# A change to a kernel

A Trainium2 kernel in Tile. Each change is traced through the code before it is run; then its result is given, and at the end why.

## The inputs

From the reference program:

~~~python
kernel_name = 'mk_conv_preact_d1_conv_nchw256_8b64b0'
def setup_inputs(seed: int = 0):
    np.random.seed(seed)
    _w = jnp.asarray
    def _rec_inputs():
        import jax
        import jax.numpy as jnp
        _gk = jax.random.key(seed)
        x = 7.22e-05 + 1 * jax.random.normal(jax.random.fold_in(_gk, 1), (32, 256, 32, 32), jnp.float32)
        return x
    x = _rec_inputs()
    def _L0_conv_setup():
        import jax, jax.numpy as jnp
        import numpy as np
        N_HEADS = 8
        EMBED_C = 256
        OUT_C = 256
        MASK_CENTER = True
        def _to_multihead(t):
            B, C, S = t.shape
            return jnp.transpose(t.reshape(B, N_HEADS, C // N_HEADS, S), (0, 1, 3, 2))
        key = jax.random.key(seed)
        ks = jax.random.split(key, 5)
        B, C, H, W = (32, 256, 32, 32)
        x = jax.random.normal(ks[0], (B, C, H, W), dtype=jnp.float32)
        s = 1.0 / np.sqrt(C)
        q_w = jax.random.normal(ks[1], (EMBED_C, C), dtype=jnp.float32) * s
        q_b = jax.random.normal(ks[2], (EMBED_C,), dtype=jnp.float32) * s
        kv_w = jax.random.normal(ks[3], (EMBED_C + OUT_C, C), dtype=jnp.float32) * s
        kv_b = jax.random.normal(ks[4], (EMBED_C + OUT_C,), dtype=jnp.float32) * s
        return {'x': x, 'q_w': q_w, 'q_b': q_b, 'kv_w': kv_w, 'kv_b': kv_b}
    _L0_conv_all = _L0_conv_setup()
    _L0_conv_in = {k: v for k, v in _L0_conv_all.items() if k in ('q_w', 'q_b', 'kv_w', 'kv_b', )}
    del _L0_conv_all
    return {
        "x": x,
        "L0_conv_q_w": _L0_conv_in["q_w"],
        "L0_conv_q_b": _L0_conv_in["q_b"],
        "L0_conv_kv_w": _L0_conv_in["kv_w"],
        "L0_conv_kv_b": _L0_conv_in["kv_b"],
    }
~~~

## The kernel

This version passes the check below. Parts that the changes do not touch are left out, as marked.

~~~python
import math
from contextlib import ExitStack
import concourse.bass as bass
import concourse.tile as tile
from concourse import mybir
from concourse.masks import make_identity
from concourse._compat import with_exitstack
F32 = mybir.dt.float32
I32 = mybir.dt.int32
AF = mybir.ActivationFunctionType
ALU = mybir.AluOpType
AX = mybir.AxisListType
ENG = mybir.EngineType
PSUM = bass.MemoryType.PSUM
P = 128
HD = 32
CPG = 8
HALF = 512
MASKED = -10000.0
LOWEST = -1.0e30
SUM_MIN = 1.0e-20
SUM_MAX = 1.0e20
HALFBANK = HALF // 2
ROW = 64
# ... lines 25 to 34 left out
):
    nc = tc.nc
    B, C, H, W = x.shape
    S = H * W
    NG = C // P
    NB = S // P
    NH = S // HALF
    BPH = HALF // P
    SCALE = 1.0 / math.sqrt(HD)
    const = ctx.enter_context(tc.tile_pool(name="const", bufs=1))
    x_in = x.rearrange("b (g p) h w -> b p g (h w)", p=P)
    x_out = out.rearrange("b (g p) h w -> b p g (h w)", p=P)
    ident = const.tile([P, P], F32, name="ident")
    make_identity(nc, ident)
    ones = const.tile([P, 1], F32, name="ones")
    nc.gpsimd.memset(ones, 1.0)
    power = const.tile([P, NG], F32, name="power")
    nc.gpsimd.memset(power, -0.5)
    pick = const.tile([P, HD], F32, name="pick")
    nc.gpsimd.memset(pick, 1.0)
    avg = const.tile([P, P // CPG, CPG], F32, name="avg")
# ... lines 56 to 59 left out
    )
    nc.gpsimd.affine_select(
        out=avg, in_=avg, pattern=[[CPG, P // CPG], [0, CPG]],
        compare_op=ALU.is_ge, fill=0.0, base=CPG - 1, channel_multiplier=-1,
    )
    avg = avg.rearrange("p a b -> p (a b)")
    in_range = const.tile([P, ROW + 1], F32, name="in_range")
    nc.gpsimd.memset(in_range, 1.0)
    eps = const.tile([P, 1], F32, name="eps")
    nc.gpsimd.memset(eps, 1e-5)
    wT = const.tile([P, NG, 3 * C], F32, name="wT")
    qk_bias = const.tile([P, 2, NG], F32, name="qk_bias")
    v_bias_col = const.tile([P, NG], F32, name="v_bias_col")
    def unshifted():
        live = {}
        bank_free = tc.alloc_semaphore("bank_free")
        xpool = tc.alloc_tile_pool(name="xpool", bufs=4)
        def load(b):
            live["x", b] = xpool.tile([P, NG, S], F32, tag="x", name=f"x_{b}")
            for g in range(NG):
                nc.sync.dma_start(out=live["x", b][:, g, :], in_=x_in[b, :, g, :])
        load(0)
        work = tc.alloc_tile_pool(name="work", bufs=2)
        qkpool = tc.alloc_tile_pool(name="qkpool", bufs=3)
        epool = tc.alloc_tile_pool(name="epool", bufs=3)
        small = tc.alloc_tile_pool(name="small", bufs=2)
        dram = tc.alloc_tile_pool(name="dram", bufs=2, space=bass.MemoryType.DRAM)
        ps_s = tc.alloc_tile_pool(name="ps_s", bufs=3, space=PSUM)
        ps_o = tc.alloc_tile_pool(name="ps_o", bufs=1, space=PSUM)
        ps_m = tc.alloc_tile_pool(name="ps_m", bufs=1, space=PSUM)
        pools = [xpool, work, qkpool, epool, small, dram, ps_s, ps_o, ps_m]
        def misc(name):
            return ps_m.tile([P, HALF], F32, tag="misc", name=name)
        def load_weights():
            for n, w in enumerate((q_w, kv_w[0:C], kv_w[C : 2 * C])):
                live["wn", n] = epool.tile([P, 4, HALFBANK], F32, tag="eh", bufs=4, name=f"wn_{n}")[:, :NG, :C]
                nc.sync.dma_start(out=live["wn", n], in_=w.rearrange("(o p) c -> p o c", p=P))
            nc.sync.dma_start(out=qk_bias[:, 0, :], in_=q_b.rearrange("(g p) -> p g", p=P))
            nc.sync.dma_start(out=qk_bias[:, 1, :], in_=kv_b[0:C].rearrange("(g p) -> p g", p=P))
            nc.sync.dma_start(out=v_bias_col, in_=kv_b[C : 2 * C].rearrange("(g p) -> p g", p=P))
        def turn_weights(n):
            wn = live["wn", n]
            pt = ps_s.tile([P, 2, HALF], F32, tag="sT", name=f"wt_{n}")
            for cc in range(NG):
                for o in range(NG):
                    nc.tensor.transpose(pt[:, cc, o * P : (o + 1) * P], wn[:, o, cc * P : (cc + 1) * P], ident)
            nc.scalar.copy(wT[:, :, n * C : (n + 1) * C], pt[:, :, :C])
        def keep_busy(n):
            pt = ps_s.tile([P, 2, HALF], F32, tag="sT", name="busy")
            for _ in range(n):
                nc.tensor.matmul(pt[:, 0, :P], lhsT=ident, rhs=ident, start=True, stop=True)
        def spare(name):
            live["turn"] = live.get("turn", -1) + 1
            if live["turn"] in (1, 3, 5):
                return ps_o.tile([P, HALF], F32, tag="acc", name=name)
            return misc(name)
        def product(out, lhsT, rhs, start=True, stop=True):
            for c in range(P // HD):
                part = slice(HD * c, HD * (c + 1))
                nc.tensor.matmul(
                    out[part], lhsT=lhsT[:, part], rhs=rhs, start=start, stop=stop, skip_group_check=True
                )
        def norm_channels(b, g):
            if g == 0:
                live["mv", b] = small.tile([P, NG, 2], F32, tag="mv", name=f"mv_{b}")
            st = small.tile([P, NH, 6], F32, tag="st", name=f"st_{b}_{g}")
            for c in range(NH):
                nc.vector.bn_stats(st[:, c, :], live["x", b][:, g, c * HALF : (c + 1) * HALF])
            nc.vector.bn_aggr(live["mv", b][:, g, :], st)
        def norm_mean(b):
            mv = live["mv", b]
            pm = misc(f"pm_{b}")
            product(pm[:, :NG], avg, mv[:, :, 0])
            mean = small.tile([P, NG], F32, tag="mean", name=f"mean_{b}")
            nc.scalar.activation(mean, pm[:, :NG], AF.Identity, scale=-1.0)
            live["minus_mean", b] = mean
        def norm_deviation(b):
            mv, minus_mean = live["mv", b], live["minus_mean", b]
            dev = small.tile([P, NG], F32, tag="dev", name=f"dev_{b}")
            nc.vector.tensor_add(dev, mv[:, :, 0], minus_mean)
            nc.vector.tensor_mul(dev, dev, dev)
            nc.vector.tensor_add(dev, dev, mv[:, :, 1])
            live["dev", b] = dev
        def norm_variance(b):
            pv = misc(f"pv_{b}")
            product(pv[:, :NG], avg, live.pop(("dev", b)))
            rstd = small.tile([P, NG], F32, tag="rstd", name=f"rstd_{b}")
            nc.scalar.activation(rstd, pv[:, :NG], AF.Identity, bias=eps)
            live["rstd", b] = rstd
        def norm_rstd(b):
            rstd = live["rstd", b]
            nc.gpsimd.tensor_tensor(rstd, rstd, power, ALU.pow)
            live["shift", b] = small.tile([P, NG], F32, tag="shift", name=f"shift_{b}")
            nc.gpsimd.tensor_tensor(live["shift", b], live["minus_mean", b], rstd, ALU.mult)
        def norm_apply(b, hf, g):
            if (hf, g) == (0, 0):
                live["xn", b] = work.tile([P, NG, S], F32, tag="xn", name=f"xn_{b}")
            cols = slice(hf * HALF, (hf + 1) * HALF)
            xn, xt = live["xn", b][:, g, cols], live["x", b][:, g, cols]
            rstd = live["rstd", b][:, g : g + 1]
            if b == 0:
                nc.vector.tensor_scalar(xn, xt, live["minus_mean", b][:, g : g + 1], rstd, ALU.add, ALU.mult)
            else:
                nc.scalar.activation(xn, xt, AF.Identity, bias=live["shift", b][:, g : g + 1], scale=rstd)
        def project_qk(b, g, n, hf):
            key = ("qk"[n], b, g)
            if hf == 0:
                live[key] = qkpool.tile([P, S], F32, tag="qk"[n], name=f"{'qk'[n]}_{b}_{g}")
# ... lines 168 to 177 left out
        def project_v(b, n):
            if n == 0:
                live["v", b] = work.tile([P, NB, C], F32, tag="v", name=f"v_{b}")
            pp = spare(f"ppv_{b}_{n}").rearrange("p (s c) -> p s c", c=C)
            for s in range(2):
                for cc in range(NG):
                    product(
                        pp[:, s, :], live["xn", b][:, cc, (2 * n + s) * P : (2 * n + s + 1) * P],
                        wT[:, cc, 2 * C : 3 * C], start=cc == 0, stop=cc == NG - 1,
                    )
            nc.scalar.copy(live["v", b][:, 2 * n : 2 * n + 2, :], pp)
        def projections(b):
            qk = [[lambda g=g, hf=hf, n=n: project_qk(b, g, n, hf) for n in range(2)] for g in range(NG) for hf in range(NH)]
            v = [lambda n=n: project_v(b, n) for n in range(NB // 2)]
            return qk[0] + v[:1] + qk[1][:1] + v[1:2] + qk[1][1:] + qk[2] + v[2:] + qk[3]
        def piece(g, hf, k, part=None):
            d = k - hf * BPH
            if d == 1:
                blocks = [(k, slice(P, HALF), slice(P, HALF)), (k + 2, slice(0, P), slice(3 * P, HALF))]
            elif d == 2:
                blocks = [(k, slice(0, HALFBANK), slice(HALFBANK, HALF))]
            elif part is not None:
                blocks = [(k, slice(0, HALFBANK), slice(part * HALFBANK, (part + 1) * HALFBANK))]
            else:
                blocks = [(k, slice(0, HALF), slice(0, HALF))]
            return g, hf, k, part, tuple(blocks)
        def scores_of(pc, pair, j, n=0):
            b, (g, hf, k, part, blocks) = pc
            rows = slice(HD * j, HD * (j + 1))
            kb, cols, of = blocks[n]
            return nc.tensor.matmul(
                pair[:, cols], lhsT=live["k", b, g][rows, kb * P : (kb + 1) * P],
                rhs=live["q", b, g][rows, hf * HALF + of.start : hf * HALF + of.stop],
                start=True, stop=True, skip_group_check=True,
            )
        def mask(pc, e):
            g, hf, k, part, blocks = pc
            if k < hf * BPH:
                return
            n = len(blocks)
            diagonal = e[:, :, : n * P].rearrange("p j (n q) -> p j n q", q=P)
            nc.gpsimd.affine_select(
                out=diagonal, in_=diagonal, pattern=[[0, 4], [0, n], [1, P]],
                compare_op=ALU.is_gt, fill=0.0, base=0, channel_multiplier=-1,
            )
            if k == 0:
                nc.gpsimd.memset(e[0:1, :, 0:1], 1.0)
        def scores(b, full, half):
            tag = "e0" if full[2] == 0 else "e"
            name = f"{b}_{full[0]}_{full[1]}_{full[2]}"
            e = epool.tile([P, 4, HALF], F32, tag=tag, bufs=4 if tag == "e0" else 3, name=f"{tag}_{name}")
            eh = epool.tile([P, 4, HALFBANK], F32, tag="eh", bufs=4, name=f"eh_{name}")
            pairs = [ps_s.tile([P, 2, HALF], F32, tag="sT", name=f"sT_{name}_{a}") for a in range(3)]
            short = pairs[2].rearrange("p bank (n q) -> p bank n q", n=2)
            first = [scores_of((b, half), short[:, j % 2, 1, :], j) for j in (2, 3)]
            for n in range(len(full[4])):
                for j in range(4):
                    scores_of((b, full), pairs[j // 2][:, j % 2, :], j, n)
            for ins in first:
                ins.then_inc(bank_free, 1)
                tc.no_tile_sem_insts.add(ins.ins.name)
            live["free"] = live.get("free", 0) + len(first)
            wait = nc.tensor.wait_ge(bank_free, live["free"])
            for ins in first:
                tc.declare_no_dep(wait.ins, ins.ins, reason="the semaphore orders them")
            for j in range(2):
                lo = scores_of((b, half), short[:, j, 0, :], j)
                for ins in first:
                    tc.declare_no_dep(lo.ins, ins.ins, reason="the semaphore orders them")
            for a in range(3):
                if a == 2:
                    exp = nc.scalar.activation(eh.rearrange("p (n bank) q -> p bank n q", n=2), short, AF.Exp)
                else:
                    nc.scalar.activation(e[:, 2 * a : 2 * a + 2, :], pairs[a], AF.Exp)
            for ins in first:
                tc.add_to_no_dep_group(f"first_{name}", ins.ins)
                tc.add_to_no_dep_group("first", ins.ins)
            tc.declare_no_dep(exp.ins, group=f"first_{name}", reason="through the last two products")
            tc.declare_fence(exp.ins, group=f"first_{name}")
            mask(full, e)
            mask(half, eh)
            live["e", b, full], live["e", b, half] = e, eh
        def values(b, pc, summed=True):
            g, hf, k, part, blocks = pc
            first, last = k == 0, k == hf * BPH + (1 if hf == 0 else 2)
            e = live.pop(("e", b, pc)) if summed else live["e", b, pc]
            if first:
                live["acc"] = ps_o.tile([P, HALF], F32, tag="acc", name=f"acc_{b}_{g}_{hf}")
                live["sum", b, g, hf] = e
            acc, total = live["acc"], live["sum", b, g, hf]
            for kb, cols, of in blocks:
                for j in range(4):
                    h = 4 * g + j
                    nc.tensor.matmul(
                        acc[HD * j : HD * (j + 1), of], lhsT=live["v", b][:, kb, h * HD : (h + 1) * HD],
                        rhs=e[:, j, cols], start=first, stop=last, skip_group_check=True,
                    )
                if not first and summed:
                    nc.vector.tensor_add(total[:, :, of], total[:, :, of], e[:, :, cols])
            if last:
                num = work.tile([P, HALF], F32, tag="num", bufs=8, name=f"num_{b}_{g}_{hf}")
                nc.scalar.copy(num, acc)
                live["num", b, NH * g + hf] = num
        def fold(b, n, rows):
            total = live["sum", b, *divmod(n, NH)]
            if (n, rows) == (1, HD):
                nc.gpsimd.drain()
            nc.gpsimd.dma_start(out=total[:rows], in_=total[rows : 2 * rows], accum_op=ALU.add)
        def stack(b, n):
            if n == 0:
                live["folded", b] = work.tile([P, 4, HALF], F32, tag="folded", bufs=1, name=f"folded_{b}")
            total = live.pop(("sum", b, *divmod(n, NH)))
            nc.sync.dma_start(out=live["folded", b][n * HD : (n + 1) * HD], in_=total[:HD])
        def sum_folded(b, heads):
            if heads.start == 0:
                live["rows", b] = small.tile([P, ROW], F32, tag="rows", name=f"rows_{b}")
            for j in heads:
                turned = small.tile([P, HALF], F32, tag="den", name=f"turned_{b}_{j}")
                nc.vector.transpose(turned, live["folded", b][:, j, :])
                nc.vector.tensor_reduce(
                    live["rows", b][:, j * HALF // HD : (j + 1) * HALF // HD],
                    turned.rearrange("p (k r) -> p k r", r=HD), AX.X, ALU.add,
                )
        def sum_keys(pd, e, cols, of, start=True, stop=True):
            for j in range(4):
                nc.tensor.matmul(
                    pd[HD * j : HD * (j + 1), of], lhsT=pick, rhs=e[:, j, cols],
                    start=start, stop=stop, skip_group_check=True,
                )
        def sum_piece(b, pc, start=False, stop=False):
            if start:
                live["pd", b] = misc(f"pd_{b}")
            e = live.pop(("e", b, pc))
            for kb, cols, of in pc[4]:
                sum_keys(live["pd", b], e, cols, of, start, stop)
        def sum_total(b):
            sum_keys(
                live["pd", b], live["sum", b, NG - 1, NH - 1], slice(0, HALF), slice(0, HALF), False, False
            )
        def sums(b, g, hf):
            n = NH * g + hf
            den = small.tile([P, HALF], F32, tag="den", name=f"den_{b}_{n}")
            if (b, n) == (B - 1, 3):
                pd = live["pd", b]
            else:
                pd = misc(f"pd_{b}_{n}")
                sum_keys(pd, live.pop(("sum", b, g, hf)), slice(0, HALF), slice(0, HALF))
            if n >= 2:
                most = small.tile([P, 1], F32, tag="most", name=f"most_{n}")
                nc.scalar.activation(den, pd, AF.Identity, accum_out=most)
                live["most", n], live["den", n] = most, pd if n == 3 else den
                return
            nc.scalar.copy(den, pd)
            if n == 0:
                live["sums", b] = dram.tile([4, 4, HALF], F32, tag="sums", name=f"sums_{b}")
            nc.sync.dma_start(out=live["sums", b][n], in_=den[::HD, :])
        def spread_rows(t):
            return t.rearrange("n j (r c) -> (n j r) c", c=ROW)
        def gather(b, ns):
            if ns.start == 0:
                live["rows", b] = small.tile([P, ROW], F32, tag="rows", name=f"rows_{b}")
            part = slice(ns.start * HD, ns.stop * HD)
            nc.sync.dma_start(out=live["rows", b][part], in_=spread_rows(live["sums", b])[part])
        def check_sums(b, ns):
            part = slice(ns.start * HD, ns.stop * HD)
            rows, ok = live["rows", b][part], in_range[part, :ROW]
            nc.vector.scalar_tensor_tensor(ok, rows, SUM_MIN, ok, ALU.is_ge, ALU.mult)
            nc.vector.scalar_tensor_tensor(ok, rows, SUM_MAX, ok, ALU.is_le, ALU.mult)
        def invert(b, ns):
            part = slice(ns.start * HD, ns.stop * HD)
            inv = small.tile([P, ROW], F32, tag="inv", name=f"inv_{b}_{ns.start}")
            nc.vector.reciprocal(inv[part], live["rows", b][part])
            live["inv", b] = dram.tile([4, 4, HALF], F32, tag="inv", name=f"inverses_{b}_{ns.start}")
            if b == B - 1:
                nc.sync.dma_start(out=spread_rows(live["inv", b])[part], in_=inv[part])
            else:
                turned = small.tile([P, ROW], F32, tag="inv_turned", name=f"inv_turned_{b}")
                nc.vector.transpose(turned, inv)
                for n in ns:
                    nc.sync.dma_start(
                        out=live["inv", b][n].rearrange("(a j) (m c) -> (j m) a c", a=2, c=HD),
                        in_=turned[n * HD : (n + 1) * HD].rearrange("p (a c) -> p a c", a=2),
                    )
            for n in ns:
                nc.sync.dma_start(
                    out=inverses(b, n),
                    in_=live["inv", b][n].unsqueeze(1).broadcast_to([4, HD, HALF]),
                )
        def inverses(b, n):
            if b < B - 1:
                live["rb", b, n] = work.tile([P, HALF], F32, tag="rb", bufs=4, name=f"rb_{b}_{n}")
            else:
                if n == 0:
                    live["rb_last"] = work.tile([P, 4, HALF], F32, tag="folded", bufs=1, name="rb_last")
                live["rb", b, n] = live["rb_last"][:, n, :]
            return live["rb", b, n]
        def finish(b, n, within=slice(0, HALF)):
            g, hf = divmod(n, NH)
            cols = slice(hf * HALF + within.start, hf * HALF + within.stop)
            num, rb, xt = live["num", b, n], live["rb", b, n][:, within], live["x", b]
            nc.vector.tensor_mul(rb, num[:, within], rb)
            nc.vector.scalar_tensor_tensor(rb, rb, v_bias_col[:, g : g + 1], xt[:, g, cols], ALU.add, ALU.add)
            if cols.start == 0:
                nc.vector.tensor_copy(rb[:, 0:1], xt[:, g, 0:1])
            nc.sync.dma_start(out=x_out[b, :, g, cols], in_=rb)
        def quotient_aside(b, n, within=slice(0, HALF)):
            g, hf = divmod(n, NH)
            cols = slice(hf * HALF + within.start, hf * HALF + within.stop)
            num, rb = live["num", b, n], live["rb", b, n][:, within]
            nc.gpsimd.tensor_tensor(rb, num[:, within], rb, ALU.mult)
            nc.gpsimd.tensor_tensor(rb, rb, live["x", b][:, g, cols], ALU.add)
        def out_aside(b, n, within=slice(0, HALF)):
            g, hf = divmod(n, NH)
            cols = slice(hf * HALF + within.start, hf * HALF + within.stop)
            rb = live["rb", b, n][:, within]
            nc.scalar.activation(rb, rb, AF.Identity, bias=v_bias_col[:, g : g + 1])
            if cols.start == 0:
                nc.scalar.copy(rb[:, 0:1], live["x", b][:, g, 0:1])
            nc.sync.dma_start(out=x_out[b, :, g, cols], in_=rb)
        def check_here(n, ok):
            least = small.tile([P, 1], F32, tag="least", name=f"least_{n}")
            junk = small.tile([P, HALF], F32, tag="den", name=f"junk_{n}")
            nc.vector.tensor_scalar(junk, live["den", n], SUM_MIN, 1.0, ALU.is_ge, ALU.min, accum_out=least)
            nc.vector.scalar_tensor_tensor(ok, live["most", n], SUM_MAX, least, ALU.is_le, ALU.mult)
        def invert_here(b, n, within):
            nc.vector.reciprocal(live["rb", b, n][:, within], live["den", n][:, within])
        def end_last(b):
            worst = const.tile([P, 1], F32, name="worst")
            ok = const.tile([P, 1], F32, name="ok")
            nc.vector.tensor_reduce(worst, in_range, AX.X, ALU.min)
            both = [slice(c * HALFBANK, (c + 1) * HALFBANK) for c in range(2)]
            inverses(b, 3)
            invert_here(b, 3, both[0])
            quotient_aside(b, 3, both[0])
            check_here(3, ok)
            invert_here(b, 3, both[1])
            pc = ps_o.tile([P, HALF], F32, tag="acc", name="pc")
            nc.tensor.matmul(pc[0:1, 0:1], lhsT=worst, rhs=ok, start=True, stop=True)
            outside = const.tile([1, 1], I32, name="outside")
            nc.vector.tensor_scalar(outside, pc[0:1, 0:1], -1.0, float(P), ALU.mult, ALU.add)
            out_aside(b, 3, both[0])
            finish(b, 3, both[1])
            return outside
        visits, products = [], []
        for g in range(NG):
            f = [[piece(g, 0, k) for k in range(3)], [piece(g, 1, k) for k in range(7)]]
# ... lines 424 to 432 left out
        N = len(visits)
        at, after = {}, {}
        def when(i, f, where=at):
            where.setdefault(i, []).append(f)
        def prepare(b, whens):
            for n, f in zip(whens, [
                lambda: norm_channels(b, 0), lambda: norm_channels(b, 1), lambda: norm_mean(b),
                lambda: norm_deviation(b), lambda: norm_variance(b), lambda: norm_rstd(b),
            ] + [lambda hf=hf, g=g: norm_apply(b, hf, g) for hf in range(NH) for g in range(NG)]):
                if n is None:
                    f()
                else:
                    when(n, f, after)
        PROJECT = (-5, -4, -3, -2, -1, 0, 1, 2, 3, 4, 5, 6)
        PREPARE = (-16, -15, -9, -9, -8, -8, -7, -6, -5, -3)
        SUMS = (3, 7, 9, 13)
        FINISH = ((N + 13, N + 13, N + 14, N + 15), (N + 9, N + 9, N + 10, N + 10))
        every = range(4)
        with tc.manual_schedule(engines={ENG.PE, ENG.Activation, ENG.DVE, ENG.Pool}):
            load_weights()
            if B > 1:
                load(1)
            junk = small.tile([P, 1], F32, tag="most", name="junk")
# ... lines 456 to 473 left out
            for n, f in zip((None, None, None, 0, 0, 0) + PROJECT[6:], units):
                if n is None:
                    f()
                else:
                    when(n, f)
            if B > 1:
                prepare(1, (None, None, 0, 1, 2, 2, 3, 4, 5, 7))
            for b in range(B):
                first, last, late = b * N, b == B - 1, b == B - 2
                if b >= 1:
                    for n, f in zip(PROJECT if not last else PROJECT[:-1] + (8,), projections(b)):
                        when(first + n, f)
                if b >= 2:
                    when(max(first - 2 * N + 6, 0), lambda b=b: load(b))
                    prepare(b, [first + n for n in PREPARE])
                for n in every:
                    v = first + (N if last and n == 3 else SUMS[n])
                    if last:
                        when(v, lambda b=b, n=n: sums(b, *divmod(n, NH)), after)
                    else:
                        when(v, lambda b=b, n=n: fold(b, n, 2 * HD), after)
                        when(v + 2, lambda b=b, n=n: fold(b, n, HD), after)
                        when(v + 4, lambda b=b, n=n: stack(b, n))
                if not last:
                    when(first + N + 6, lambda b=b: sum_folded(b, every[:2]), after)
                    when(first + N + 7, lambda b=b: sum_folded(b, every[2:]), after)
                    when(first + N + 8, lambda b=b: check_sums(b, every))
                    when(first + N + 8, lambda b=b: invert(b, every))
                    for n in every:
                        when(first + FINISH[late][n], lambda b=b, n=n: finish(b, n), at if FINISH[late][n] == N + 10 else after)
                else:
                    for n in every[:2]:
                        when(first + N - 5 + n, lambda b=b, n=n: gather(b, every[n : n + 1]))
                        when(first + N - 4 + n, lambda b=b, n=n: check_sums(b, every[n : n + 1]))
                        when(first + N - 4 + n, lambda b=b, n=n: invert(b, every[n : n + 1]))
                        when(first + N - 2 + 2 * n, lambda b=b, n=n: quotient_aside(b, n), after)
                        when(first + N - 1 + n, lambda b=b, n=n: out_aside(b, n), after)
                    when(first + N - 2, lambda b=b: check_here(2, in_range[:, ROW : ROW + 1]))
                    when(first + N - 2, lambda b=b: inverses(b, 2))
                    when(first + N - 2, lambda b=b: invert_here(b, 2, slice(0, HALF)))
                    when(first + N, lambda b=b: finish(b, 2))
            for i in range(B * N + 1):
                if i < B * N:
                    scores(i // N, *visits[i % N])
                for f in at.pop(i, ()):
                    f()
                for n, pc in enumerate(products[(i - 1) % N] if i else ()):
                    values((i - 1) // N, pc, i < B * N - 2)
                    if i == B * N:
                        sum_piece(B - 1, pc, stop=n == 1)
                        if n == 0:
                            sum_total(B - 1)
                if i == B * N - 1:
                    for n, pc in enumerate(products[N - 2] + products[N - 3]):
                        sum_piece(B - 1, pc, start=n == 0)
                for f in after.pop(i, ()):
                    f()
            assert not at and not after
            outside = end_last(B - 1)
        for p in reversed(pools):
# ... lines 534 to 538 left out
    def shifted():
        with ExitStack() as inner:
            pool = inner.enter_context(tc.tile_pool(name="g_pool", bufs=1))
            rows = inner.enter_context(tc.tile_pool(name="g_rows", bufs=2))
            ps_a = inner.enter_context(tc.tile_pool(name="g_ps_a", bufs=2, space=PSUM))
            ps_b = inner.enter_context(tc.tile_pool(name="g_ps_b", bufs=2, space=PSUM))
            ps_c = inner.enter_context(tc.tile_pool(name="g_ps_c", bufs=2, space=PSUM))
            v_bias = pool.tile([P, C], F32, name="v_bias")
            nc.sync.dma_start(out=v_bias, in_=kv_b[C : 2 * C].rearrange("(o c) -> o c", o=1).broadcast_to([P, C]))
            masked_bias = pool.tile([P, 1], F32, name="masked_bias")
            nc.gpsimd.memset(masked_bias, MASKED)
            hidden_i = pool.tile([P, NB], I32, name="hidden_i")
            nc.gpsimd.iota(hidden_i, pattern=[[-P, NB]], base=S, channel_multiplier=-1)
            hidden = pool.tile([P, NB], F32, name="hidden")
            nc.vector.tensor_copy(hidden, hidden_i)
            mask = pool.tile([P, P], F32, name="mask")
# ... lines 555 to 559 left out
            with tc.For_i(0, B, 1) as b:
                xt = pool.tile([P, NG, S], F32, name="g_x")
                nc.sync.dma_start(out=xt, in_=x_in[bass.ds(b, 1)].rearrange("o p g s -> p (o g) s"))
                mv = rows.tile([P, NG, 2], F32, name="g_mv")
                for g in range(NG):
                    st = rows.tile([P, NH, 6], F32, name="g_st")
# ... lines 566 to 568 left out
                pm = ps_c.tile([P, HALF], F32, tag="c", name="g_pm")
                nc.tensor.matmul(pm[:, :NG], lhsT=avg, rhs=mv[:, :, 0], start=True, stop=True)
                mean = rows.tile([P, NG], F32, name="g_mean")
                nc.vector.tensor_copy(mean, pm[:, :NG])
                dev = rows.tile([P, NG], F32, name="g_dev")
# ... lines 574 to 576 left out
                pv = ps_c.tile([P, HALF], F32, tag="c", name="g_pv")
                nc.tensor.matmul(pv[:, :NG], lhsT=avg, rhs=dev, start=True, stop=True)
                rstd = rows.tile([P, NG], F32, name="g_rstd")
                nc.vector.tensor_scalar_add(rstd, pv[:, :NG], 1e-5)
                nc.gpsimd.tensor_tensor(rstd, rstd, power, ALU.pow)
                xn = pool.tile([P, NG, S], F32, name="g_xn")
# ... lines 583 to 586 left out
                v = pool.tile([P, NB, C], F32, name="g_v")
                for k in range(NB):
                    pp = ps_c.tile([P, HALF], F32, tag="c", name="g_ppv")
# ... lines 590 to 595 left out
                y = pool.tile([P, NG, S], F32, name="g_y")
                for g in range(NG):
                    qk = []
                    for n in range(2):
                        t = pool.tile([P, S], F32, name=f"g_{'qk'[n]}")
                        for hf in range(NH):
                            pp = ps_c.tile([P, HALF], F32, tag="c", name="g_pp")
# ... lines 603 to 613 left out
                    for i in range(NB):
                        n_k = (i + 1) * P
                        acc = ps_c.tile([P, HALF], F32, tag="c", name="g_acc")
                        for j in range(4):
                            part = slice(HD * j, HD * (j + 1))
                            h = 4 * g + j
                            sc = ps_a.tile([P, S], F32, tag="sc", name="g_sc")
# ... lines 621 to 628 left out
                            shift = rows.tile([P, 1], F32, name="g_shift")
                            nc.vector.tensor_reduce(shift, sc[:, :n_k], AX.X, ALU.max)
                            nc.vector.tensor_scalar(shift, shift, -1.0, -MASKED, ALU.mult, ALU.min)
                            rest = rows.tile([P, 1], F32, name="g_rest")
                            nc.scalar.activation(rest, shift, AF.Exp, bias=masked_bias)
                            nc.vector.tensor_mul(rest, rest, hidden[:, i : i + 1])
                            e = rows.tile([P, S], F32, name="g_e")
                            total = rows.tile([P, 1], F32, name="g_total")
# ... lines 637 to 640 left out
                            eT = rows.tile([P, NB, P], F32, name="g_eT")
                            for k in range(i + 1):
                                pt = ps_b.tile([P, P], F32, tag="pt", name="g_pt")
# ... lines 644 to 657 left out
_INS = ["x", "L0_conv_q_w", "L0_conv_q_b", "L0_conv_kv_w", "L0_conv_kv_b"]
def kernel(**inputs):
# ... lines 660 to 666 left out
    for name in _INS:
        a = _np.ascontiguousarray(inputs[name])
        arrays[f"in_{name}_dram"] = a
        args.append(nc.dram_tensor(f"in_{name}_dram", a.shape, _mybir.dt.from_np(a.dtype), kind="ExternalInput").ap())
    shape = inputs["x"].shape
    args.append(nc.dram_tensor("out_0_dram", shape, _mybir.dt.float32, kind="ExternalOutput").ap())
# ... lines 673 to 677 left out
~~~

## The check

Each version is built for the chip and then run in the instruction-level simulator with its race detector on. The run must end, and the outputs must be finite and agree with the reference within bounds. A version can fail by a data race, a semaphore race, a deadlock, NaN or inf, wrong values, a read of memory that it has not written, or a refusal by the build. The simulator fills memory that was never written with NaN and refuses most reads of bytes that still belong to an earlier tile. Tile gives a tile its slot at its first write; tiles of one tag take their slots in the order in which the code first writes them, while other ready work may be reordered; a deadlock over slots is found when the kernel is built.

## Change 1, to the kernel above

~~~diff
--- before.py
+++ after.py
@@ -63,7 +63,7 @@
         compare_op=ALU.is_ge, fill=0.0, base=CPG - 1, channel_multiplier=-1,
     )
     avg = avg.rearrange("p a b -> p (a b)")
-    in_range = const.tile([P, ROW + 1], F32, name="in_range")
+    in_range = const.tile([P, ROW], F32, name="in_range")
     nc.gpsimd.memset(in_range, 1.0)
     eps = const.tile([P, 1], F32, name="eps")
     nc.gpsimd.memset(eps, 1e-5)
@@ -210,18 +210,18 @@
                 rhs=live["q", b, g][rows, hf * HALF + of.start : hf * HALF + of.stop],
                 start=True, stop=True, skip_group_check=True,
             )
-        def mask(pc, e):
+        def mask(pc, e, heads=slice(0, 4)):
             g, hf, k, part, blocks = pc
             if k < hf * BPH:
                 return
             n = len(blocks)
-            diagonal = e[:, :, : n * P].rearrange("p j (n q) -> p j n q", q=P)
+            diagonal = e[:, heads, : n * P].rearrange("p j (n q) -> p j n q", q=P)
             nc.gpsimd.affine_select(
-                out=diagonal, in_=diagonal, pattern=[[0, 4], [0, n], [1, P]],
+                out=diagonal, in_=diagonal, pattern=[[0, heads.stop - heads.start], [0, n], [1, P]],
                 compare_op=ALU.is_gt, fill=0.0, base=0, channel_multiplier=-1,
             )
             if k == 0:
-                nc.gpsimd.memset(e[0:1, :, 0:1], 1.0)
+                nc.gpsimd.memset(e[0:1, heads, 0:1], 1.0)
         def scores(b, full, half):
             tag = "e0" if full[2] == 0 else "e"
             name = f"{b}_{full[0]}_{full[1]}_{full[2]}"
@@ -229,10 +229,12 @@
             eh = epool.tile([P, 4, HALFBANK], F32, tag="eh", bufs=4, name=f"eh_{name}")
             pairs = [ps_s.tile([P, 2, HALF], F32, tag="sT", name=f"sT_{name}_{a}") for a in range(3)]
             short = pairs[2].rearrange("p bank (n q) -> p bank n q", n=2)
-            first = [scores_of((b, half), short[:, j % 2, 1, :], j) for j in (2, 3)]
+            last = b == B - 1 and full[:2] == (NG - 1, NH - 1) and half[2] == NB - 2
+            first = [] if last else [scores_of((b, half), short[:, j % 2, 1, :], j) for j in (2, 3)]
             for n in range(len(full[4])):
                 for j in range(4):
                     scores_of((b, full), pairs[j // 2][:, j % 2, :], j, n)
+                first = first or [scores_of((b, half), short[:, j % 2, 1, :], j) for j in (2, 3)]
             for ins in first:
                 ins.then_inc(bank_free, 1)
                 tc.no_tile_sem_insts.add(ins.ins.name)
@@ -254,17 +256,18 @@
                 tc.add_to_no_dep_group("first", ins.ins)
             tc.declare_no_dep(exp.ins, group=f"first_{name}", reason="through the last two products")
             tc.declare_fence(exp.ins, group=f"first_{name}")
-            mask(full, e)
+            for heads in (range(2), range(2, 4)) if last else (range(4),):
+                mask(full, e, slice(heads.start, heads.stop))
             mask(half, eh)
             live["e", b, full], live["e", b, half] = e, eh
         def values(b, pc, summed=True):
             g, hf, k, part, blocks = pc
             first, last = k == 0, k == hf * BPH + (1 if hf == 0 else 2)
-            e = live.pop(("e", b, pc)) if summed else live["e", b, pc]
+            e = live.pop(("e", b, pc))
             if first:
                 live["acc"] = ps_o.tile([P, HALF], F32, tag="acc", name=f"acc_{b}_{g}_{hf}")
                 live["sum", b, g, hf] = e
-            acc, total = live["acc"], live["sum", b, g, hf]
+            acc = live["acc"]
             for kb, cols, of in blocks:
                 for j in range(4):
                     h = 4 * g + j
@@ -273,8 +276,11 @@
                         rhs=e[:, j, cols], start=first, stop=last, skip_group_check=True,
                     )
                 if not first and summed:
+                    total = live["sum", b, g, hf]
                     nc.vector.tensor_add(total[:, :, of], total[:, :, of], e[:, :, cols])
-            if last:
+            if last and (b, g, hf) == (B - 1, NG - 1, NH - 1):
+                live["num", b, NH * g + hf] = acc
+            elif last:
                 num = work.tile([P, HALF], F32, tag="num", bufs=8, name=f"num_{b}_{g}_{hf}")
                 nc.scalar.copy(num, acc)
                 live["num", b, NH * g + hf] = num
@@ -304,73 +310,61 @@
                     pd[HD * j : HD * (j + 1), of], lhsT=pick, rhs=e[:, j, cols],
                     start=start, stop=stop, skip_group_check=True,
                 )
-        def sum_piece(b, pc, start=False, stop=False):
-            if start:
-                live["pd", b] = misc(f"pd_{b}")
-            e = live.pop(("e", b, pc))
+        def sum_piece(b, pc, stop=False):
+            e = live["e", b, pc]
             for kb, cols, of in pc[4]:
-                sum_keys(live["pd", b], e, cols, of, start, stop)
-        def sum_total(b):
-            sum_keys(
-                live["pd", b], live["sum", b, NG - 1, NH - 1], slice(0, HALF), slice(0, HALF), False, False
-            )
-        def sums(b, g, hf):
-            n = NH * g + hf
-            den = small.tile([P, HALF], F32, tag="den", name=f"den_{b}_{n}")
-            if (b, n) == (B - 1, 3):
-                pd = live["pd", b]
+                sum_keys(live["den", 3], e, cols, of, False, stop)
+        def sums(b, n):
+            pd = misc(f"pd_{b}_{n}")
+            sum_keys(pd, live.pop(("sum", b, *divmod(n, NH))), slice(0, HALF), slice(0, HALF), True, n < 3)
+            if n == 3:
+                live["den", n] = pd
             else:
-                pd = misc(f"pd_{b}_{n}")
-                sum_keys(pd, live.pop(("sum", b, g, hf)), slice(0, HALF), slice(0, HALF))
-            if n >= 2:
-                most = small.tile([P, 1], F32, tag="most", name=f"most_{n}")
-                nc.scalar.activation(den, pd, AF.Identity, accum_out=most)
-                live["most", n], live["den", n] = most, pd if n == 3 else den
-                return
-            nc.scalar.copy(den, pd)
-            if n == 0:
-                live["sums", b] = dram.tile([4, 4, HALF], F32, tag="sums", name=f"sums_{b}")
-            nc.sync.dma_start(out=live["sums", b][n], in_=den[::HD, :])
-        def spread_rows(t):
-            return t.rearrange("n j (r c) -> (n j r) c", c=ROW)
-        def gather(b, ns):
-            if ns.start == 0:
-                live["rows", b] = small.tile([P, ROW], F32, tag="rows", name=f"rows_{b}")
-            part = slice(ns.start * HD, ns.stop * HD)
-            nc.sync.dma_start(out=live["rows", b][part], in_=spread_rows(live["sums", b])[part])
-        def check_sums(b, ns):
-            part = slice(ns.start * HD, ns.stop * HD)
-            rows, ok = live["rows", b][part], in_range[part, :ROW]
+                live["den", n] = small.tile([P, HALF], F32, tag="den", name=f"den_{b}_{n}")
+                nc.scalar.copy(live["den", n], pd)
+        def check_sums(rows):
+            ok = in_range[:, : rows.shape[1]]
             nc.vector.scalar_tensor_tensor(ok, rows, SUM_MIN, ok, ALU.is_ge, ALU.mult)
             nc.vector.scalar_tensor_tensor(ok, rows, SUM_MAX, ok, ALU.is_le, ALU.mult)
-        def invert(b, ns):
-            part = slice(ns.start * HD, ns.stop * HD)
-            inv = small.tile([P, ROW], F32, tag="inv", name=f"inv_{b}_{ns.start}")
-            nc.vector.reciprocal(inv[part], live["rows", b][part])
-            live["inv", b] = dram.tile([4, 4, HALF], F32, tag="inv", name=f"inverses_{b}_{ns.start}")
-            if b == B - 1:
-                nc.sync.dma_start(out=spread_rows(live["inv", b])[part], in_=inv[part])
-            else:
-                turned = small.tile([P, ROW], F32, tag="inv_turned", name=f"inv_turned_{b}")
-                nc.vector.transpose(turned, inv)
-                for n in ns:
-                    nc.sync.dma_start(
-                        out=live["inv", b][n].rearrange("(a j) (m c) -> (j m) a c", a=2, c=HD),
-                        in_=turned[n * HD : (n + 1) * HD].rearrange("p (a c) -> p a c", a=2),
-                    )
-            for n in ns:
+        def invert(b):
+            rows = live["rows", b]
+            check_sums(rows)
+            inv = small.tile([P, ROW], F32, tag="inv", name=f"inv_{b}")
+            nc.vector.reciprocal(inv, rows)
+            turned = small.tile([P, ROW], F32, tag="inv_turned", name=f"inv_turned_{b}")
+            nc.vector.transpose(turned, inv)
+            spread = dram.tile([4, 4, HALF], F32, tag="inv", name=f"inverses_{b}")
+            for n in range(4):
                 nc.sync.dma_start(
-                    out=inverses(b, n),
-                    in_=live["inv", b][n].unsqueeze(1).broadcast_to([4, HD, HALF]),
+                    out=spread[n].rearrange("(a j) (m c) -> (j m) a c", a=2, c=HD),
+                    in_=turned[n * HD : (n + 1) * HD].rearrange("p (a c) -> p a c", a=2),
+                )
+            for n in range(4):
+                nc.sync.dma_start(
+                    out=inverses(b, n), in_=spread[n].unsqueeze(1).broadcast_to([4, HD, HALF]),
                 )
         def inverses(b, n):
-            if b < B - 1:
+            if b < B - 1 or n == 0:
                 live["rb", b, n] = work.tile([P, HALF], F32, tag="rb", bufs=4, name=f"rb_{b}_{n}")
             else:
-                if n == 0:
+                if n == 1:
                     live["rb_last"] = work.tile([P, 4, HALF], F32, tag="folded", bufs=1, name="rb_last")
                 live["rb", b, n] = live["rb_last"][:, n, :]
             return live["rb", b, n]
+        def invert_here(b, n, within=slice(0, HALF)):
+            if within.start == 0:
+                inverses(b, n)
+            k = (within.stop - within.start) // HD
+            turned = small.tile([P, HALF], F32, tag="den", name=f"turned_{b}_{n}_{within.start}")[:, : k * HD]
+            nc.vector.transpose(turned, live["den", n][:, within])
+            rows = turned.rearrange("p (k r) -> p k r", r=HD)[:, :, 0]
+            check_sums(rows)
+            inv = small.tile([P, ROW], F32, tag="inv", name=f"inv_{b}_{n}_{within.start}")[:, :k]
+            nc.vector.reciprocal(inv, rows)
+            nc.vector.transpose(
+                live["rb", b, n][:, within].rearrange("p (k r) -> p k r", r=HD),
+                inv.unsqueeze(2).broadcast_to([P, k, HD]),
+            )
         def finish(b, n, within=slice(0, HALF)):
             g, hf = divmod(n, NH)
             cols = slice(hf * HALF + within.start, hf * HALF + within.stop)
@@ -380,43 +374,29 @@
             if cols.start == 0:
                 nc.vector.tensor_copy(rb[:, 0:1], xt[:, g, 0:1])
             nc.sync.dma_start(out=x_out[b, :, g, cols], in_=rb)
-        def quotient_aside(b, n, within=slice(0, HALF)):
+        def finish_aside(b, n):
             g, hf = divmod(n, NH)
-            cols = slice(hf * HALF + within.start, hf * HALF + within.stop)
-            num, rb = live["num", b, n], live["rb", b, n][:, within]
-            nc.gpsimd.tensor_tensor(rb, num[:, within], rb, ALU.mult)
-            nc.gpsimd.tensor_tensor(rb, rb, live["x", b][:, g, cols], ALU.add)
-        def out_aside(b, n, within=slice(0, HALF)):
-            g, hf = divmod(n, NH)
-            cols = slice(hf * HALF + within.start, hf * HALF + within.stop)
-            rb = live["rb", b, n][:, within]
+            cols = slice(hf * HALF, (hf + 1) * HALF)
+            rb, xt = live["rb", b, n], live["x", b]
+            nc.gpsimd.tensor_tensor(rb, live["num", b, n], rb, ALU.mult)
+            nc.gpsimd.tensor_tensor(rb, rb, xt[:, g, cols], ALU.add)
             nc.scalar.activation(rb, rb, AF.Identity, bias=v_bias_col[:, g : g + 1])
             if cols.start == 0:
-                nc.scalar.copy(rb[:, 0:1], live["x", b][:, g, 0:1])
+                nc.scalar.copy(rb[:, 0:1], xt[:, g, 0:1])
             nc.sync.dma_start(out=x_out[b, :, g, cols], in_=rb)
-        def check_here(n, ok):
-            least = small.tile([P, 1], F32, tag="least", name=f"least_{n}")
-            junk = small.tile([P, HALF], F32, tag="den", name=f"junk_{n}")
-            nc.vector.tensor_scalar(junk, live["den", n], SUM_MIN, 1.0, ALU.is_ge, ALU.min, accum_out=least)
-            nc.vector.scalar_tensor_tensor(ok, live["most", n], SUM_MAX, least, ALU.is_le, ALU.mult)
-        def invert_here(b, n, within):
-            nc.vector.reciprocal(live["rb", b, n][:, within], live["den", n][:, within])
         def end_last(b):
+            both = [slice(c * HALFBANK, (c + 1) * HALFBANK) for c in range(2)]
+            for part in both:
+                invert_here(b, 3, part)
             worst = const.tile([P, 1], F32, name="worst")
-            ok = const.tile([P, 1], F32, name="ok")
             nc.vector.tensor_reduce(worst, in_range, AX.X, ALU.min)
-            both = [slice(c * HALFBANK, (c + 1) * HALFBANK) for c in range(2)]
-            inverses(b, 3)
-            invert_here(b, 3, both[0])
-            quotient_aside(b, 3, both[0])
-            check_here(3, ok)
-            invert_here(b, 3, both[1])
-            pc = ps_o.tile([P, HALF], F32, tag="acc", name="pc")
-            nc.tensor.matmul(pc[0:1, 0:1], lhsT=worst, rhs=ok, start=True, stop=True)
+            pc = misc("pc")
+            nc.tensor.matmul(pc[0:1, 0:1], lhsT=worst, rhs=ones, start=True, stop=True)
+            finish(b, 3, both[1])
+            finish(b, 2)
             outside = const.tile([1, 1], I32, name="outside")
             nc.vector.tensor_scalar(outside, pc[0:1, 0:1], -1.0, float(P), ALU.mult, ALU.add)
-            out_aside(b, 3, both[0])
-            finish(b, 3, both[1])
+            finish(b, 3, both[0])
             return outside
         visits, products = [], []
         for g in range(NG):
@@ -446,7 +426,7 @@
         PROJECT = (-5, -4, -3, -2, -1, 0, 1, 2, 3, 4, 5, 6)
         PREPARE = (-16, -15, -9, -9, -8, -8, -7, -6, -5, -3)
         SUMS = (3, 7, 9, 13)
-        FINISH = ((N + 13, N + 13, N + 14, N + 15), (N + 9, N + 9, N + 10, N + 10))
+        FINISH = (N + 13, N + 13, N + 14, N + 15)
         every = range(4)
         with tc.manual_schedule(engines={ENG.PE, ENG.Activation, ENG.DVE, ENG.Pool}):
             load_weights()
@@ -479,53 +459,51 @@
             if B > 1:
                 prepare(1, (None, None, 0, 1, 2, 2, 3, 4, 5, 7))
             for b in range(B):
-                first, last, late = b * N, b == B - 1, b == B - 2
+                first, last = b * N, b == B - 1
                 if b >= 1:
                     for n, f in zip(PROJECT if not last else PROJECT[:-1] + (8,), projections(b)):
                         when(first + n, f)
                 if b >= 2:
                     when(max(first - 2 * N + 6, 0), lambda b=b: load(b))
                     prepare(b, [first + n for n in PREPARE])
-                for n in every:
-                    v = first + (N if last and n == 3 else SUMS[n])
-                    if last:
-                        when(v, lambda b=b, n=n: sums(b, *divmod(n, NH)), after)
-                    else:
+                if not last:
+                    for n in every:
+                        v = first + SUMS[n]
                         when(v, lambda b=b, n=n: fold(b, n, 2 * HD), after)
                         when(v + 2, lambda b=b, n=n: fold(b, n, HD), after)
                         when(v + 4, lambda b=b, n=n: stack(b, n))
-                if not last:
                     when(first + N + 6, lambda b=b: sum_folded(b, every[:2]), after)
                     when(first + N + 7, lambda b=b: sum_folded(b, every[2:]), after)
-                    when(first + N + 8, lambda b=b: check_sums(b, every))
-                    when(first + N + 8, lambda b=b: invert(b, every))
+                    when(first + N + 8, lambda b=b: invert(b))
+                if b < B - 2:
                     for n in every:
-                        when(first + FINISH[late][n], lambda b=b, n=n: finish(b, n), at if FINISH[late][n] == N + 10 else after)
+                        when(first + FINISH[n], lambda b=b, n=n: finish(b, n), after)
+                elif not last:
+                    for n in every[:2]:
+                        when(first + N + 10 + n, lambda b=b, n=n: finish(b, n), after)
+                    for n in every[2:]:
+                        when(first + 2 * N, lambda b=b, n=n: finish_aside(b, n), after)
                 else:
-                    for n in every[:2]:
-                        when(first + N - 5 + n, lambda b=b, n=n: gather(b, every[n : n + 1]))
-                        when(first + N - 4 + n, lambda b=b, n=n: check_sums(b, every[n : n + 1]))
-                        when(first + N - 4 + n, lambda b=b, n=n: invert(b, every[n : n + 1]))
-                        when(first + N - 2 + 2 * n, lambda b=b, n=n: quotient_aside(b, n), after)
-                        when(first + N - 1 + n, lambda b=b, n=n: out_aside(b, n), after)
-                    when(first + N - 2, lambda b=b: check_here(2, in_range[:, ROW : ROW + 1]))
-                    when(first + N - 2, lambda b=b: inverses(b, 2))
-                    when(first + N - 2, lambda b=b: invert_here(b, 2, slice(0, HALF)))
-                    when(first + N, lambda b=b: finish(b, 2))
+                    for n in every[:3]:
+                        v = first + SUMS[n]
+                        when(v, lambda b=b, n=n: sums(b, n), after)
+                        v += 1 + n // 2
+                        when(v, lambda b=b, n=n: invert_here(b, n), after)
+                        if n < 2:
+                            when(v, lambda b=b, n=n: finish(b, n), after)
             for i in range(B * N + 1):
                 if i < B * N:
                     scores(i // N, *visits[i % N])
                 for f in at.pop(i, ()):
                     f()
-                for n, pc in enumerate(products[(i - 1) % N] if i else ()):
-                    values((i - 1) // N, pc, i < B * N - 2)
-                    if i == B * N:
+                pcs = products[(i - 1) % N] if i else ()
+                if i == B * N:
+                    for n, pc in enumerate(pcs):
                         sum_piece(B - 1, pc, stop=n == 1)
-                        if n == 0:
-                            sum_total(B - 1)
+                for pc in pcs:
+                    values((i - 1) // N, pc, i < B * N)
                 if i == B * N - 1:
-                    for n, pc in enumerate(products[N - 2] + products[N - 3]):
-                        sum_piece(B - 1, pc, start=n == 0)
+                    sums(B - 1, 3)
                 for f in after.pop(i, ()):
                     f()
             assert not at and not after
~~~

### Trace

1. Hunks in order.
 - `in_range` shrinks from 65 to 64 columns.
 - `mask` gains `heads`.
 - `scores` issues `first` after the first block in one `last` visit and splits that visit's mask.
 - `values` always pops `e`, fetches `total` late, and keeps the final `acc` in PSUM as `num`.
 - `sum_piece`, `sums`, `check_sums`, `invert` and `inverses` are rewritten; `gather`, `sum_total`, `check_here`, the "sums" DRAM tag and the other "most" tiles go.
 - `invert_here` becomes transpose, reciprocal, transpose.
 - `finish_aside` replaces two functions; `end_last` is reordered and `pc` moves to tag "misc".
 - `FINISH`, the `when` calls and the main loop change.

2. Visit count. Per g, half 0 costs 2.5 full pieces and half 1 costs 6.5; two g give 18, and a visit does 1.5, so N = 12. Let T = (B-1)·12 = 372; the loop ends at i = 384.

3. Can `first` be empty at the wait? In the `last` visit half is k = 6, and full, a k of (1,1), has at least one block. After n = 0, `first = first or [...]` makes two matmuls; a further n leaves them. In other visits `first` is already non-empty. `live["free"]` grows by 2 each time, and the increments and the wait stay on PE in program order with increments ahead. The count is met.

4. Do the row tiles collide in a bank? j = 2 and 3 write banks 0 and 1 of `pairs[2]`. Later full blocks write `pairs[0]` and `pairs[1]`, each bank by one j only. The j = 0, 1 products follow `wait_ge(bank_free, ...)`, so the Trainium skill's PSUM rule on different row tiles holds. Slots: first writes now run pairs 0, 1, 2 instead of 2, 0, 1. All three slots are freed by the previous visit's exps 0, 1, 2, and the new `first` overwrites after such an exp. No later sT tile exists.

5. Mask: `slice(0,2)` and `slice(2,4)` give patterns of 2 heads, n blocks, 128 columns, the shape of `diagonal`. Heads 0-1 come from exp 0, heads 2-3 from exp 1. All four are covered.

6. Is every key counted once for n = 3? Formerly products N-3, N-2 and N-1 went to `pd` and the rest through `sum_total`. Now i = 382 and 383 have `summed` true, so N-3 and N-2 enter `total`; at 383 `sums(B-1, 3)` starts `pd` from it. At 384 both pieces of N-1 are added by `sum_piece` before `values` pops them. `total` was popped at 383, but it is now read only under `summed`, false at 384. The start matmuls cover 512 columns in each of four quadrants and later ones carry start false, so the written bits are set. Closed by `sum_keys(live["den", 3], e, cols, of, False, stop)`.

7. The inversion. `pick` is all ones, so in quadrant j every row of den equals sum_j. The first transpose gives turned[32j+a, 32k+r] = sum_j[32k+a]; column r = 0 is a [128, k] set, k = 16 or 8. The second reads inv broadcast over 32 columns: out[32j+a, 32k+r] = inv[32j+r, k] = 1/sum_j[32k+r]. That is the value every row needs. The range test hits `in_range[:, :k]`; `invert` uses all 64.

8. Is that last transpose a legal operand? Output and input are both [128, k, 32] fp32, the input with a zero step. Each run of 32 is one block, so the stream order is right. The skill gives 32×32 blocks on VectorE but does not say whether the builder takes a 3-D stepped input there. This stays an open risk.

9. Slots of "rb", four. B-3's finishes run at T+1, T+1, T+2, T+3. `inverses(B-1, 0)` runs at T+4, then `finish` in the same place. `invert(B-2)` at T+8 takes four; the fourth waits for that finish's output DMA, already issued. No cycle. "folded", one slot: B-2's is last read by `sum_folded` at T+7, and `rb_last` is first written at T+8 in the after list. n = 2 at T+11 and n = 3 at the end find `live["rb_last"]` set.

10. "den", two slots: den_0 at T+3 and its turned at T+4; four turned at T+6 and T+7; den_1 at T+7 after them by registration order, turned at T+8; den_2 at T+9, turned at T+11. Every reuse waits only for earlier readers. The lambdas capture b and n, and do not use `v`.

11. num. B-2's n = 2, 3 stay to i = 384; with three of the last batch, the eight slots are enough. The last `num` is `acc` in ps_o, with no later "acc" tile. `finish(b, 3, ...)` reads it on VectorE beside an SBUF rb: one PSUM input, as the skill's PSUM page permits. `finish_aside` on GpSimd runs for B-2, whose num is SBUF, so GpSimd touches no PSUM.

12. Misc bank. `pd_31_3` is first written at i = 383. Its readers are the two transposes heading `end_last`. `pc` then waits for them, and `tensor_scalar` reads `pc` after the matmul. No misc tile is created between: projections end at T+8 and sums n = 2 at T+9. Is num ready at T+4? The sum for n = 0 was already complete at T+3 for the last batch, and its closing piece copies `acc`. `ones` is written by its memset; `worst` reads 64 columns all set to 1.0 and multiplied by comparisons, so the dot product gives 128 and `outside` gives 0.

13. Keys of the when calls: the largest is first + 2N = 384 for B-2, within the loop, so `assert not at and not after` holds. Outputs: last batch n = 0, 1 at T+4 and T+8, n = 2 and both halves of n = 3 in `end_last`; B-2 n = 0, 1 at T+10, T+11, n = 2, 3 at 384. Every quarter is stored once. Column 0 is replaced in n = 0 and n = 2 by both finish forms.

14. Left-out lines of kernel, project_qk and shifted cannot be judged; a hidden use of a removed name is not shown. No race, slot cycle or arithmetic fault was found. The riskiest new access is the broadcast transpose into rb; its values close through `inv.unsqueeze(2).broadcast_to([P, k, HD])`, with only builder acceptance open. The forecast is that the version will pass.

Verdict before the run: it passes the check (chance of passing: 77 in 100).

### Result

The version passed the check. It also gave the right result on a Trainium2 chip.

## Why change 1 passed

A near version deadlocked:

~~~text
DeadlockException: Deadlock detected!
Tile rb_last_20181 (needed by I-20188, InstStreamTranspose from kernel.py::364) is waiting for a slot of tag 'folded' of pool 'work' (bufs=1); all of that tag's slots are held by folded_30_19695.
If the tiles on a line above must be live at the same time, raise bufs= for their tag or give some of them another tag.
  line 651, in kernel: with _tile.TileContext(nc) as tc:
~~~

From that version to this one:

~~~diff
--- before.py
+++ after.py
@@ -345,8 +345,8 @@
                 )
         def inverses(b, n):
-            if b < B - 1:
+            if b < B - 1 or n == 0:
                 live["rb", b, n] = work.tile([P, HALF], F32, tag="rb", bufs=4, name=f"rb_{b}_{n}")
             else:
-                if n == 0:
+                if n == 1:
                     live["rb_last"] = work.tile([P, 4, HALF], F32, tag="folded", bufs=1, name="rb_last")
                 live["rb", b, n] = live["rb_last"][:, n, :]
~~~

The tightest place is the single slot of tag "folded". `folded_30` (batch B-2) is filled by `stack` up to i = T+5 and last read by `sum_folded` at T+6 and T+7, with T = 372. The change moves the last batch's first inversion to T+4 (`SUMS[0]` = 3, plus 1 + 0 // 2).

What keeps it right is `if b < B - 1 or n == 0:`, which gives quarter 0 a slot of tag "rb". `rb_last` is then first written by `invert_here` for n = 1 at T+8, after both `sum_folded` calls.

The near version sends n = 0 to `rb_last` and so needs the slot at T+4. Its message says `rb_last_20181`, needed by an InstStreamTranspose, waits for "folded", held by `folded_30_19695`. The rest of the cycle is likely this: that transpose stands in VectorE's hand-ordered stream ahead of the `nc.vector.transpose` calls that would free the slot.

The kernel before the change also used `rb_last` from n = 0, but its `invert` ran at `first + N - 4 + n`, T+8 for n = 0, and that protected it.

The message names the waiting tile, the one slot (bufs=1) and its holder; that a slot passes on only after its holder's last access is how Tile releases slots. The i values come from the code.

The trace in hindsight. Step 9 decided it: it places the last read of "folded" at T+7 and the first write of `rb_last` at T+8, and the recount gives the same, with four "rb" slots freed by B-3's finishes at T+1, T+1, T+2 and T+3. The near run confirms that this order matters. The result settles step 8: the builder takes the stepped broadcast transpose, and the values are right in the check and on the chip. Step 2's visit count, step 4's "No later sT tile exists", step 6's assignment of pieces and step 12's claim that n = 0 is complete by T+3 lean on the left-out lines that build `visits` and `products`.

To carry over. When a change moves a tile's first write earlier under a hand-written schedule and its tag has one slot, compare the new loop index with the last read of the tile that holds the slot, and check whether both stand on one engine's stream.
